# A change to a kernel

A Trainium2 kernel in Tile for eight cores. Each change is traced through the code before it is run; then its result is given, and at the end why.

## The inputs

From the reference program:

~~~python
kernel_name = 'mk_metaformer_d1_conv_nhwc768_r2_e43b19'
~~~

The reference program's inputs, by name, type and shape, before any split over the cores:

~~~text
x: bfloat16 [4, 32, 32, 384]
L0_conv_in_proj_w: bfloat16 [384, 384]
L0_conv_conv_w: bfloat16 [192, 1, 3, 3]
L0_conv_conv_b: bfloat16 [192]
L0_conv_x_proj_w: bfloat16 [4, 56, 192]
L0_conv_dt_projs_w: bfloat16 [4, 192, 24]
L0_conv_dt_projs_b: bfloat16 [4, 192]
L0_conv_A_logs: bfloat16 [768, 16]
L0_conv_Ds: bfloat16 [768]
L0_conv_out_norm_g: bfloat16 [192]
L0_conv_out_norm_b: bfloat16 [192]
L0_conv_out_proj_w: bfloat16 [384, 192]
L0_ffn_Wg: bfloat16 [8, 384]
L0_ffn_bg: bfloat16 [8]
L0_ffn_W1: bfloat16 [8, 469, 384]
L0_ffn_W2: bfloat16 [8, 469, 384]
L0_ffn_W3: bfloat16 [8, 384, 469]
~~~

## The kernel

This version passes the check below. Parts that the changes do not touch are left out, as marked.

~~~python
import numpy as np
import concourse.bass as bass
import concourse.tile as tile
from concourse import mybir
from concourse.libnrt import PhysicalAddress
from concourse.replica_groups import get_dma_mask_from_physical, get_hbm_peer, logical_to_physical_core_id
BF = mybir.dt.bfloat16
F32 = mybir.dt.float32
I32 = mybir.dt.int32
A = mybir.AluOpType
AF = mybir.ActivationFunctionType
AX = mybir.AxisListType
DS = bass.ds
GROUPS = [list(range(8))]
D = 384
DI = 192
N = 16
R = 24
L = 1024
F = 469
E = 8
NBLK = 15
NP = 8
BS = 64
NT = 8
PB = ("core_a", "core_b")
ALL = ("core_a", "core_b", "hbm")
def input_shard_spec():
    return {
        "x": (PB, None, None, None),
        "L0_conv_x_proj_w": ("hbm", None, None),
        "L0_conv_dt_projs_w": ("hbm", None, None),
        "L0_conv_dt_projs_b": ("hbm", None),
        "L0_conv_A_logs": ("hbm", None),
        "L0_conv_Ds": ("hbm",),
        "L0_ffn_W1": (ALL, None, None),
        "L0_ffn_W2": (ALL, None, None),
        "L0_ffn_W3": (ALL, None, None),
    }
def _consts(nc):
    import ml_dtypes
    bf = ml_dtypes.bfloat16
    eye = np.eye(128, dtype=np.float32)
    flip = eye[::-1].copy()
    tri = np.triu(np.ones((128, 128), np.float32), 1)
    i64 = np.tile(np.eye(64, dtype=np.float32), (2, 2))
    io = np.tile(np.arange(128, dtype=np.float32)[None, :], (128, 1))
    blk = np.concatenate([eye, flip, tri, i64, io], axis=1).astype(bf)
    blks = np.arange(NBLK, dtype=np.float32)[None, :]
    pslot = -np.arange(128, dtype=np.float32)[:, None] - 128.0 * np.arange(NP, dtype=np.float32)[None, :]
    bst = np.tile(blks, (128, 1))
    erow = np.tile((8.0 - np.arange(8, dtype=np.float32))[None, :], (128, 1))
    thr = np.tile((BS * np.arange(NT, dtype=np.float32))[None, :], (128, 1))
# ... lines 54 to 56 left out
def _rank_addr(arm, r):
    base = arm.logical - arm.logical % 8
    return PhysicalAddress.from_phys(logical_to_physical_core_id(base + r, arm.node_id_4, trn_type="TRN2"))
def kernel(tc, ins, outs):
    nc = tc.nc
    V, G, S, T, SY = nc.vector, nc.gpsimd, nc.scalar, nc.tensor, nc.sync
    ins = {k: v[tuple(slice(None) for _ in v.shape)] for k, v in ins.items()}
    out = outs[0][:, :, :, :]
    xin = ins["x"].rearrange("b h w d -> (b h w) d")
    pid = nc.partition_id()
    par = pid % 2
    cblk, cmisc = _consts(nc)
    def psview(t, n):
        return t[:].rearrange("p (a b) -> p a b", b=n)
    def gsplit(t):
        return t[:].rearrange("p (q c) -> p c q", c=8)
    import contextlib
    st = contextlib.ExitStack()
    with st:
        P = st.enter_context(tc.sbuf_pool(name="keep", bufs=1))
        PS = st.enter_context(tc.psum_pool(name="ps", bufs=2))
        DR = st.enter_context(tc.tile_pool(name="dr", bufs=1, space=bass.MemoryType.DRAM))
        mid = contextlib.ExitStack()
        M = mid.enter_context(tc.sbuf_pool(name="mid", bufs=1))
        pro = contextlib.ExitStack()
        Q = pro.enter_context(tc.sbuf_pool(name="pro", bufs=1))
        man = contextlib.ExitStack()
        man.enter_context(tc.manual_schedule())
        x_sb = P.tile([128, 8, D], BF, name="x_sb")
        cb = P.tile([128, 640], BF, name="cb")
        wip = Q.tile([128, 3, D], BF, name="wip")
        cwn = Q.tile([128, 2, 9], BF, name="cwn")
        cbias = P.tile([128, 2], BF, name="cbias")
        wx = Q.tile([56, 2, DI], BF, name="wx")
        wdt = Q.tile([128, 2, 2, R], BF, name="wdt")
        alog = P.tile([128, 3, N], BF, name="alog")
        dsb = P.tile([128, 3, 1], BF, name="dsb")
        dtb = P.tile([128, 3, 1], BF, name="dtb")
        msc = P.tile([128, NP + NBLK + 8 + NT], F32, name="msc")
        gbc = P.tile([128, DI], BF, name="gbc")
        bbc = P.tile([128, DI], BF, name="bbc")
        bgb = P.tile([1, E], BF, name="bgb")
        wgn = P.tile([8, D], BF, name="wgn")
        won = P.tile([128, 3, DI], BF, name="won")
        def load_t(q, dst, src2d):
            v = src2d.rearrange("(k d) n -> d k n", k=2)
            q.dma_start(dst[:, 0:2, :], v[0:128])
            q.dma_start(dst[0:64, 2, :], v[128:192, 0])
            q.dma_start(dst[64:128, 2, :], v[128:192, 1])
        S.dma_start(cb[:], cblk[:, :])
        load_t(G, alog, ins["L0_conv_A_logs"])
        G.dma_start(wip[:], ins["L0_conv_in_proj_w"].rearrange("(a p) d -> p a d", p=128))
        for c in range(8):
            (S if c % 2 else SY).dma_start(x_sb[:, c, :], xin[DS((par * (7 - 2 * c) + c) * 128, 128), :])
        scr = P.tile([128, 1], F32, name="scr")
        eps6 = P.tile([128, 1], F32, name="eps6")
        eps5 = P.tile([128, 1], F32, name="eps5")
        wz = Q.tile([128, 512], BF, name="wz")
        V.memset(eps5[:], 1e-5)
        V.memset(eps6[:], 1e-6)
        V.memset(wz[:], 0.0)
        def preload(fn):
            S.activation(scr[:], eps5[:], fn)
        preload(AF.Exp)
        cw_in = ins["L0_conv_conv_w"].rearrange("d a h w -> d (a h w)")
        cbv = ins["L0_conv_conv_b"].unsqueeze(1)
        G.dma_start(cwn[:, 0, :], cw_in[0:128, :])
        G.dma_start(cwn[0:64, 1, :], cw_in[128:192, :])
        G.dma_start(cwn[64:128, 1, :], cw_in[128:192, :])
        SY.dma_start(wx[:], ins["L0_conv_x_proj_w"].rearrange("k c d -> c k d"))
        wdv = ins["L0_conv_dt_projs_w"].rearrange("k d r -> d k r")
        SY.dma_start(wdt[:, :, 0, :], wdv[0:128])
        SY.dma_start(wdt[0:64, :, 1, :], wdv[128:192])
        SY.dma_start(cbias[:, 0:1], cbv[0:128, :])
        SY.dma_start(cbias[0:64, 1:2], cbv[128:192, :])
        SY.dma_start(cbias[64:128, 1:2], cbv[128:192, :])
        load_t(SY, dtb, ins["L0_conv_dt_projs_b"].rearrange("k d -> (k d)").unsqueeze(1))
        load_t(SY, dsb, ins["L0_conv_Ds"].unsqueeze(1))
        SY.dma_start(msc[:], cmisc[:, :])
        SY.dma_start(gbc[:], ins["L0_conv_out_norm_g"].partition_broadcast(128))
        SY.dma_start(bbc[:], ins["L0_conv_out_norm_b"].partition_broadcast(128))
        SY.dma_start(bgb[:], ins["L0_ffn_bg"].unsqueeze(0))
        SY.dma_start(wgn[:], ins["L0_ffn_Wg"][:, :])
        SY.dma_start(won[:], ins["L0_conv_out_proj_w"].rearrange("(a p) d -> p a d", p=128))
        ident, tri, i2 = cb[:, 0:128], cb[:, 256:384], cb[:, 384:512]
        i64, iota = cb[:, 384:448], cb[:, 512:640]
        perm = P.tile([128, 128], BF, name="perm")
        ones = P.tile([128, 128], BF, name="ones")
        onesf = P.tile([128, 128], F32, name="onesf")
        G.memset(ones[:], 1.0)
        G.memset(onesf[:], 1.0)
        WP = 4608
        wall = P.tile([128, E, WP], BF, name="wall")
        wallf = wall[:].rearrange("p e f -> p (e f)")
        xs = [P.tile([128, L], BF, name=f"xs{i}") for i in range(3)]
        dt01 = M.tile([128, 2, L], F32, name="dt01", tag="dt01")
        dt2 = M.tile([128, L], F32, name="dt2")
        dt = [dt01[:, 0, :], dt01[:, 1, :], dt2[:]]
        dtuT = M.tile([128, 3, 8, 128], BF, name="dtuT")
        dgs = [[M.tile([128, 8, 64], BF, name=f"dg{k}_{n}") for n in range(N)] for k in range(2)]
        am = M.tile([128, 3, N], F32, name="am")
        sz = M.tile([128, 4, DI], BF, name="sz")
        wn = M.tile([128, 4, D], BF, name="wn")
        bT = M.tile([128, 2, 8, N], F32, name="bT")
        bTb = M.tile([128, 2, 8, N], BF, name="bTb")
        dsd = M.tile([128, 3, 128], BF, name="dsd")
        gz = P.tile([128, 4, DI], BF, name="gz")
        bz = P.tile([128, 4, DI], BF, name="bz")
        woT0 = P.tile([128, D], BF, name="woT0")
        woT1 = P.tile([64, D], BF, name="woT1")
        wgT = P.tile([128, 3, E], BF, name="wgT")
        yk0 = P.tile([128, 512], BF, name="yk0")
        ys0 = P.tile([128, 512], BF, name="ys0")
        yk1 = P.tile([128, 512], BF, name="yk1")
        ys1 = P.tile([128, 512], BF, name="ys1")
        yr0 = P.tile([128, 512], BF, name="yr0")
        yr1 = P.tile([128, 512], BF, name="yr1")
        cdr = DR.tile([2, N, L], BF, name="cdr")
        LA = 10
        def build_dg(k, n, eng):
            d = dgs[k][n]
            if eng is S:
                for c in range(8):
                    S.mul(d[:, c, :], i64, bT[:, k, c, n:n + 1])
            else:
                eng.tensor_mul(d[:], i64.unsqueeze(1).to_broadcast([128, 8, 64]),
                               bTb[:, k, :, n].unsqueeze(2).to_broadcast([128, 8, 64]))
        dtus = {}
        def mul_dtu(t, eng):
            dtus[t] = M.tile([128, L], BF, name="dtu", tag="dtu")
            eng.tensor_mul(dtus[t][:], dt[t], xs[t][:])
        def trans_dtu(t, cp):
            for g in range(2):
                pt = PS.tile([128, 512], BF, name="ptu", tag="m")
                for c in range(4):
                    T.transpose(pt[:, c * 128:(c + 1) * 128], gsplit(dtus[t])[:, 4 * g + c], ident)
                cp(dtuT[:, t, 4 * g:4 * g + 4, :].rearrange("p c d -> p (c d)"), pt[:])
        with pro:
            W = pro.enter_context(tc.sbuf_pool(name="prow", bufs=2))
            ea = W.tile([128, 3, N], F32, name="ea")
            G.tensor_scalar(ea[:], alog[:], 80.0, None, A.min)
            S.activation(ea[:], ea[:], AF.Exp)
            preload(AF.Sqrt)
            G.tensor_scalar(am[:], ea[:], -1.0, None, A.mult)
            pwz = PS.tile([128, 512], F32, name="pwz", tag="m")
            for i in range(10):
                T.matmul(pwz[:], wz[:, 0:128], wz[:], start=True, stop=True)
            xhp = [Q.tile([128, 34, 34], BF, name="xhp0"), Q.tile([128, 34, 34], BF, name="xhp1")]
            G.memset(xhp[0][:], 0.0)
            G.memset(xhp[1][:], 0.0)
            wxT0 = Q.tile([128, 2, 64], BF, name="wxT0")
            wxT1 = Q.tile([128, 2, 64], BF, name="wxT1")
            G.memset(wxT0[:], 0.0)
            G.memset(wxT1[:], 0.0)
            G.memset(wn[64:128, 3, :], 0.0)
            wiT = Q.tile([128, 3, D], BF, name="wiT")
            wiD = Q.tile([128, 3, 128], BF, name="wiD")
            def wi_prep():
                for kt in range(3):
                    pt = PS.tile([128, 3, 128], BF, name="pt", tag="b")
                    for a in range(3):
                        T.transpose(pt[:, a, :], wip[:, a, kt * 128:(kt + 1) * 128], ident)
                    S.copy(wiT[:, kt, :], pt[:].rearrange("p a b -> p (a b)"))
                    G.tensor_copy(wiD[:, kt, :].rearrange("p (a b) -> p a b", a=2),
                                  wiT[:, kt, 128:192].unsqueeze(1).to_broadcast([128, 2, 64]))
            st6 = Q.tile([128, 8, 6], F32, name="st6")
            mv = Q.tile([128, 8, 2], F32, name="mv")
            rs = Q.tile([128, 8], F32, name="rs")
            xn = Q.tile([128, 8, D], BF, name="xn")
            xnT = Q.tile([128, 3, L], BF, name="xnT")
            cwr = Q.tile([128, 2, 2, 9], BF, name="cwr")
            cws = Q.tile([128, 2, 9], BF, name="cws")
            cds = Q.tile([128, 2, 9, 128], BF, name="cds")
            for t in range(2):
                G.tensor_copy(cwr[:, 0, t, :], cwn[:, t, :])
                G.tensor_copy(cwr[:, 1, t, :], cwn[:, t, ::-1])
            G.tensor_copy(cws[:].rearrange("p a b -> p (a b)"),
                          cwr[:, DS(par, 1), :, :].rearrange("p o a b -> p (o a b)"))
            for t, pat in ((0, ident), (1, i2)):
                G.tensor_mul(cds[:, t], pat.unsqueeze(1).to_broadcast([128, 9, 128]),
                             cws[:, t, :].unsqueeze(2).to_broadcast([128, 9, 128]))
            def norm(q):
                V.reciprocal(rs[:, 2 * q:2 * q + 2], rs[:, 2 * q:2 * q + 2])
                for c in (2 * q, 2 * q + 1):
                    V.tensor_scalar(xn[:, c, :], x_sb[:, c, :], mv[:, c, 0:1], rs[:, c:c + 1],
                                    A.subtract, A.mult)
            def warm(n):
                for _ in range(n):
                    T.matmul(pwz[:, 0:128], wz[:, 0:128], wz[:, 0:128], start=True, stop=True)
            def stat(q):
                qs = slice(2 * q, 2 * q + 2)
                for c in (2 * q, 2 * q + 1):
                    V.bn_stats(st6[:, c, :], x_sb[:, c, :])
                for c in (2 * q, 2 * q + 1):
                    V.bn_aggr(mv[:, c, :], st6[:, c, :])
                S.activation(rs[:, qs], mv[:, qs, 1], AF.Sqrt, bias=eps6[:])
            def xtr(c):
                pt = PS.tile([128, 3, 128], F32, name="ptx", tag="m")
                for kt in range(3):
                    T.matmul(pt[:, kt, :], xn[:, c, kt * 128:(kt + 1) * 128], perm[:], start=True, stop=True)
                (S.copy if c < 5 or c == 6 else V.tensor_copy)(xnT[:, :, c * 128:(c + 1) * 128], pt[:])
            def inproj(m, hf):
                hs = slice(hf * 512, (hf + 1) * 512)
                for kt in range(3):
                    T.matmul(pxh[m][:, hs], wiT[:, kt, 0:128] if m == 0 else wiD[:, kt, :],
                             xnT[:, kt, hs], start=kt == 0, stop=kt == 2)
                (S.copy if m else V.tensor_copy)(
                    xhp[m][:, 1 + 16 * hf:17 + 16 * hf, 1:33],
                    pxh[m][:, hs].rearrange("p (h w) -> p h w", w=32))
            stat(0)
            warm(20)
            wi_prep()
            stat(1)
            V.tensor_copy(perm[:], cb[:, 0:256].rearrange("p (a b) -> p a b", a=2)[:, DS(par, 1), :].rearrange("p a b -> p (a b)"))
            stat(2)
            norm(0)
            warm(8)
            pwd = PS.tile([128, L], BF, name="pwd", tag="b")
            pw, pd = pwd[:, 0:512], pwd[:, 512:1024]
            for k in range(2):
                T.transpose(pw[:, k * 64:k * 64 + 56], wx[:, k, 0:128], ident[0:56, 0:56])
            T.transpose(pw[0:64, 128:184], wx[:, 0, 128:192], ident[0:56, 0:56])
            T.transpose(pw[64:128, 192:248], wx[:, 1, 128:192], ident[0:56, 0:56])
            wdtT = Q.tile([R, 2, DI], BF, name="wdtT")
            for k in range(2):
                T.transpose(pd[0:R, k * DI:k * DI + 128], wdt[:, k, 0, :], ident)
                T.transpose(pd[0:R, k * DI + 128:k * DI + DI], wdt[0:64, k, 1, :], ident[0:64, 0:64])
            warm(6)
            xtr(0)
            xtr(1)
            warm(8)
            stat(3)
            norm(1)
            preload(AF.Silu)
            xtr(2)
            xtr(3)
            warm(8)
            norm(2)
            norm(3)
            xtr(4)
            xtr(5)
            for (d0, d1, s0) in ((0, 24, 0), (32, 48, 40), (48, 64, 24)):
                n = d1 - d0
                V.tensor_copy(wxT0[:, :, d0:d1],
                              pw[:, 0:128].rearrange("p (k c) -> p k c", k=2)[:, :, s0:s0 + n])
                for k in range(2):
                    r = slice(64 * k, 64 * k + 64)
                    V.tensor_copy(wxT1[r, k, d0:d1], pw[r, 128 + k * 64 + s0:128 + k * 64 + s0 + n])
            V.tensor_copy(wdtT[:].rearrange("p a b -> p (a b)"), pd[0:R, 0:2 * DI])
            pxh = {1: PS.tile([128, L], F32, name="pxh1", tag="b")}
            inproj(1, 0)
            xtr(6)
            xtr(7)
            pxh[0] = PS.tile([128, L], F32, name="pxh0", tag="b")
            inproj(1, 1)
            inproj(0, 0)
            inproj(0, 1)
            pc2 = PS.tile([128, L], F32, name="pc2", tag="acc", bufs=1)
            for tp in range(9):
                kh, kw = tp // 3, tp % 3
                for hf in range(2):
                    gr = slice(64 * hf, 64 * hf + 64)
                    T.matmul(pc2[:, hf * 512:(hf + 1) * 512], cds[gr, 1, tp, :],
                             xhp[1][gr, kh + 16 * hf:kh + 16 * hf + 16, kw:kw + 32],
                             start=tp == 0, stop=tp == 8)
            pc = PS.tile([128, L], F32, name="pc", tag="b")
            for hf in range(2):
                for tp in range(9):
                    kh, kw = tp // 3, tp % 3
                    T.matmul(pc[:, hf * 512:(hf + 1) * 512], cds[:, 0, tp, :],
                             xhp[0][:, kh + 16 * hf:kh + 16 * hf + 16, kw:kw + 32],
                             start=tp == 0, stop=tp == 8)
            pz = PS.tile([128, L], F32, name="pz", tag="acc", bufs=1)
            pzv = psview(pz, 256)
            for c in range(4):
                for kt in range(3):
                    T.matmul(pzv[:, c, 0:DI], xnT[:, kt, c * 128:(c + 1) * 128], wiT[:, kt, DI:2 * DI],
                             start=kt == 0, stop=kt == 2)
            S.activation(xs[2][0:64, :], pc2[0:64, :], AF.Silu, bias=cbias[0:64, 1:2])
            S.activation(xs[2][64:128, :].rearrange("p (w h) -> p h w", w=32),
                         pc2[64:128, :].rearrange("p (h w) -> p h w", w=32),
                         AF.Silu, bias=cbias[64:128, 1:2])
            for hf in range(2):
                hs = slice(hf * 512, (hf + 1) * 512)
                S.activation(xs[0][:, hs], pc[:, hs], AF.Silu, bias=cbias[:, 0:1])
                V.tensor_copy(xs[1][:].rearrange("p (w h) -> p w h", w=32)[:, :, 16 * hf:16 * hf + 16],
                              xs[0][:, hs].rearrange("p (h w) -> p w h", w=32))
            S.activation(sz[:], pzv[:, :, 0:DI], AF.Silu)
            preload(AF.Softplus)
            dc = [Q.tile([48, L], BF, name=f"dc{k}") for k in range(2)]
            pdc = {}
            def xproj(k):
                pb = PS.tile([48, L], F32, name="pdc", tag="b")
                kr = slice(64 * k, 64 * k + 64)
                for hf in range(2):
                    hs = slice(hf * 512, (hf + 1) * 512)
                    T.matmul(pb[:, hs], wxT0[:, k, 0:48], xs[k][:, hs], start=True, stop=False)
                    T.matmul(pb[:, hs], wxT1[kr, k, 0:48], xs[2][kr, hs], start=False, stop=True)
                pdc[k] = pb
            def dc_copy(k, cp):
                for hf in range(2):
                    hs = slice(hf * 512, (hf + 1) * 512)
                    cp(dc[k][:, hs], pdc[k][:, hs])
                SY.dma_start(cdr[k, :, :], dc[k][32:48, :])
            def bproj(k):
                pB = PS.tile([128, 512], F32, name="pB", tag="m")
                pBv = pB[:, 0:128].rearrange("p (c n) -> p c n", c=8)
                pB2 = PS.tile([128, 512], F32, name="pB2", tag="m")
                pB2v = pB2[:, 0:128].rearrange("p (c n) -> p c n", c=8)
                kr = slice(64 * k, 64 * k + 64)
                for c in range(8):
                    T.matmul(pBv[:, c, :], gsplit(xs[k])[:, c], wxT0[:, k, 48:64], start=True, stop=True)
                for c in range(8):
                    T.matmul(pB2v[:, c, :], gsplit(xs[2])[kr, c], wxT1[kr, k, 48:64], start=True, stop=True)
                bt1 = W.tile([128, 128], F32, name="bt1")
                V.tensor_copy(bt1[:], pB[:, 0:128])
                V.tensor_add(bT[:, k].rearrange("p c n -> p (c n)"), bt1[:], pB2[:, 0:128])
                G.tensor_copy(bTb[:, k], bT[:, k])
            def dtproj(t):
                pb = PS.tile([128, L], F32, name="pdt", tag="b")
                for hf in range(2):
                    hs = slice(hf * 512, (hf + 1) * 512)
                    if t < 2:
                        T.matmul(pb[:, hs], wdtT[:, t, 0:128], dc[t][0:R, hs], start=True, stop=True)
                    else:
                        T.matmul(pb[0:64, hs], wdtT[:, 0, 128:192], dc[0][0:R, hs], start=True, stop=True)
                        T.matmul(pb[64:128, hs], wdtT[:, 1, 128:192], dc[1][0:R, hs], start=True, stop=True)
                S.activation(dt[t], pb[:], AF.Softplus, bias=dtb[:, t, :])
            xproj(0)
            dc_copy(0, V.tensor_copy)
            xproj(1)
            dtproj(0)
            dc_copy(1, S.copy)
            bproj(0)
            mul_dtu(0, V)
            build_dg(0, 0, V)
            build_dg(0, 1, V)
            for n in range(2, 8):
                build_dg(0, n, G)
            dtproj(1)
            dtproj(2)
            trans_dtu(0, V.tensor_copy)
            bproj(1)
            build_dg(0, 8, G)
        scn = contextlib.ExitStack()
        with scn:
            W = scn.enter_context(tc.sbuf_pool(name="scw", bufs=3, reuse_waits="tile"))
            accs = {}
            def add(t, src, lhs, first, last):
                acc = accs[t // 2]
                for hf in range(2):
                    hs = slice(hf * 512, (hf + 1) * 512)
                    if t != 1:
                        T.matmul(acc[:, hs], lhs, src[:, hs], start=first, stop=last)
                    else:
                        tr = src[:].rearrange("p (w h) -> p h w", w=32)[:, 16 * hf:16 * hf + 16, :]
                        T.matmul(acc[:, hs].rearrange("p (h w) -> p h w", w=32), lhs, tr, start=False, stop=last)
            NQ = 4
            cbts, das, pbs, hcs = {}, {}, {}, {}
            def stage_a(u):
                t, n = divmod(u, N)
                if n % NQ == 0:
                    cbt = W.tile([128, NQ, L], BF, name="cbt", tag="cbt", bufs=2)
                    cbts[u // NQ] = cbt
                    if t < 2:
                        SY.dma_start(cbt[:], cdr[t, n:n + NQ, :].partition_broadcast(128))
                    else:
                        for k in range(2):
                            SY.dma_start(cbt[64 * k:64 * k + 64], cdr[k, n:n + NQ, :].partition_broadcast(64))
                da = W.tile([128, L], F32, name="da", bufs=3)
                das[u] = da
                S.activation(da[:], dt[t], AF.Exp, scale=am[:, t, n:n + 1])
            def stage_b(u):
                t, n = divmod(u, N)
                pb = PS.tile([128, L], F32, name="pbb", tag="b")
                pbs[u] = pb
                for c in range(8):
                    for g in range(2):
                        ls = slice(g * 512 + c, g * 512 + 512, 8)
                        gr = slice(64 * g, 64 * g + 64)
                        if t < 2:
                            T.matmul(pb[:, ls], dtuT[gr, t, c, :], dgs[t][n][gr, c, :], start=True, stop=True)
                        else:
                            for k in range(2):
                                kr = slice(64 * k, 64 * k + 64)
                                T.matmul(pb[kr, ls], dtuT[gr, 2, c, kr], dgs[k][n][gr, c, :],
                                         start=True, stop=True)
            def stage_c(u):
                t, n = divmod(u, N)
                h = W.tile([128, L], BF, name="h", bufs=3)
                V.tensor_tensor_scan(h[:], das[u][:], pbs[u][:], 0.0, A.mult, A.add)
                hc = W.tile([128, L], BF, name="hc", bufs=4)
                hcs[u] = hc
                dve = n in (4, 9, 14) if t < 2 else n == 15
                (V if dve else G).tensor_mul(hc[:], h[:], cbts[u // NQ][:, n % NQ, :])
            def stage_d(u):
                t, n = divmod(u, N)
                if n == 0 and t != 1:
                    accs[t // 2] = PS.tile([128, L], F32, name="acc", tag="acc", bufs=1)
                if n == 0:
                    add(t, xs[t], dsd[:, t, :], t != 1, False)
                add(t, hcs[u], ident, False, n == N - 1 and t > 0)
                if t == 1 and n == N - 1:
                    acc = accs[0]
                    S.copy(yk0[:], acc[:, 0:512])
                    S.copy(ys0[:], acc[:, 512:1024][:, ::-1])
            def prep12(i, key):
                w_ = wn
                SY.dma_start(w_[:, 0:3, :], ins[key][0, 0:384, :].rearrange("(a p) d -> p a d", p=128))
                SY.dma_start(w_[0:85, 3, :], ins[key][0, 384:469, :])
                return w_
            def prep12t(w_, i, kt):
                pt = PS.tile([128, 512], BF, name="ptw", tag="m")
                for a in range(4):
                    T.transpose(pt[:, a * 128:(a + 1) * 128], w_[:, a, kt * 128:(kt + 1) * 128], ident)
                mp = W.tile([128, 512], BF, name="mp", bufs=3)
                S.copy(mp[:], pt[:])
                hold["p"] = (mp, i * 1536 + kt * 512, 512)
            def prep3():
                w_ = wn[:].rearrange("p a d -> p (a d)").rearrange("p (a f) -> p a f", a=3)
                SY.dma_start(w_[:, :, 0:F], ins["L0_ffn_W3"][0].rearrange("(a p) f -> p a f", p=128))
                return w_
            def prep3t(w_, ft):
                pt = PS.tile([128, 512], BF, name="ptw3", tag="m")
                for a in range(3):
                    T.transpose(pt[:, a * 128:(a + 1) * 128], w_[:, a, ft * 128:(ft + 1) * 128], ident)
                mp = W.tile([128, 512], BF, name="mp", bufs=3)
                S.copy(mp[:, 0:D], pt[:, 0:D])
                hold["p"] = (mp, 3072 + ft * D, D)
            wcc = contextlib.ExitStack()
            def open_w():
                hold["cc"] = wcc.enter_context(
                    tc.collective(replica_groups=GROUPS, shared_outs=[wall[:]], sems=1))
                hold["inc"] = 0
            def send_w(last=False):
                mp, c0, cn = hold["p"]
                cc = hold["cc"]
                hold["inc"] += cc.remote_dma_broadcast_einops(
                    wall[:, :, c0:c0 + cn], mp[:, 0:cn], remote_sem=cc.sems[0], repeat="R p f -> S p R f")
                if last:
                    cc.wait_inc(cc.sems[0], hold["inc"], acquire=[wall[:]])
                    wcc.close()
            def tail_w():
                pw2 = PS.tile([128, 512], BF, name="pw2", tag="m")
                for a in range(3):
                    T.transpose(pw2[:, a * 128:(a + 1) * 128], won[:, a, 0:128], ident)
                S.copy(woT0[:], pw2[:, 0:D])
                pw3 = PS.tile([128, 512], BF, name="pw3", tag="m")
                for a in range(3):
                    T.transpose(pw3[0:64, a * 128:(a + 1) * 128], won[:, a, 128:192], ident)
                S.copy(woT1[:], pw3[0:64, 0:D])
                pw4 = PS.tile([128, 512], BF, name="pw4", tag="m")
# ... lines 509 to 512 left out
            extra = {}
            def at(u, fn):
                assert u not in extra
                extra[u] = fn
# ... lines 517 to 537 left out
            def open_y(yr, name):
                hold["yr"] = yr
                hold["y"] = ycc.enter_context(
                    tc.collective(replica_groups=GROUPS, shared_outs=[yr[:]], sems=1, stream=name))
            def send_y(ys):
                cc, yr = hold["y"], hold["yr"]
                inc = 0
                for arm in tc.SwitchCoreId([mybir.EngineType.Pool], n=128):
                    peer = get_hbm_peer(arm.pa)
                    inc = peer.peer_dma_mask.bit_count()
                    cc.remote_dma(yr[:], ys[:], remote_sem=cc.sems[0], pid=peer.peer_pid,
                                  routing_id=peer.peer_routing_id, dma_engine_mask=peer.peer_dma_mask)
                cc.wait_inc(cc.sems[0], inc, acquire=[yr[:]])
                ycc.close()
# ... lines 552 to 554 left out
            NU = 3 * N
# ... lines 556 to 585 left out
        X = st.enter_context(tc.sbuf_pool(name="ffn", bufs=1, reuse_waits="tile"))
        W = st.enter_context(tc.sbuf_pool(name="ffw", bufs=2, reuse_waits="tile"))
        py = PS.tile([128, L], F32, name="py", tag="b")
# ... lines 589 to 597 left out
        s6 = X.tile([128, 8, 6], F32, name="s6")
        mvt = X.tile([128, 8, 2], F32, name="mvt")
        rt = X.tile([128, 8], F32, name="rt")
        nbt = X.tile([128, 8], F32, name="nbt")
        def stats(i0, n, srcs):
            for c in range(n):
                V.bn_stats(s6[:, i0 + c, :], srcs[c])
            for c in range(n):
                V.bn_aggr(mvt[:, i0 + c, :], s6[:, i0 + c, :])
            sl = slice(i0, i0 + n)
            S.activation(rt[:, sl], mvt[:, sl, 1], AF.Sqrt, bias=eps5[:])
        def recip(i0, n):
            sl = slice(i0, i0 + n)
            V.reciprocal(rt[:, sl], rt[:, sl])
            V.scalar_tensor_tensor(nbt[:, sl], mvt[:, sl, 0], -1.0, rt[:, sl], A.mult, A.mult)
        oal = X.tile([128, 4, E, D], BF, name="oal")
        G.memset(oal[:], 0.0)
        yn = X.tile([128, 4, DI], BF, name="yn")
        vv = X.tile([128, 4, DI], BF, name="vv")
        pv = PS.tile([128, L], F32, name="pv", tag="b")
        vT0 = X.tile([128, 512], BF, name="vT0")
        vT1 = X.tile([64, 512], BF, name="vT1")
# ... lines 620 to 627 left out
        for hf in range(2):
# ... lines 629 to 637 left out
        for hf in range(2):
# ... lines 639 to 641 left out
            po = PS.tile([128, 2, 512], F32, name="po", tag="b")
# ... lines 643 to 649 left out
        x1 = X.tile([128, 4, D], F32, name="x1")
        x2 = X.tile([128, 4, D], BF, name="x2")
        x2T = X.tile([128, 3, 512], BF, name="x2T")
        def ln2(hf):
            stats(4 + 2 * hf, 2, [po1[hf][:, c, 0:D] for c in range(2)])
        def x2n(hf):
            recip(4 + 2 * hf, 2)
            for cc_ in range(2):
                c, i = 2 * hf + cc_, 4 + 2 * hf + cc_
                if cc_ == 0:
                    V.tensor_scalar(x2[:, c, :], po1[hf][:, cc_, 0:D], mvt[:, i, 0:1], rt[:, i:i + 1],
                                    A.subtract, A.mult)
                else:
                    S.activation(x2[:, c, :], po1[hf][:, cc_, 0:D], AF.Identity, scale=rt[:, i:i + 1],
                                 bias=nbt[:, i:i + 1])
        pg = PS.tile([128, 512], F32, name="pg", tag="acc", bufs=1)
        for hf in range(2):
            ln2(hf)
        for hf in range(2):
            x2n(hf)
            for cc_ in range(2):
                c = 2 * hf + cc_
                cs = slice(c * 128, (c + 1) * 128)
                pt = PS.tile([128, 3, 128], BF, name="ptx2", tag="m")
# ... lines 674 to 676 left out
        for hf in range(2):
# ... lines 678 to 685 left out
        mx = X.tile([128, 4], F32, name="mx")
        V.tensor_reduce(mx[:], lg, AX.X, A.max)
        eq = X.tile([128, 4, E], F32, name="eq")
# ... lines 689 to 691 left out
        m2 = X.tile([128, 4], F32, name="m2")
        V.tensor_reduce(m2[:], eq[:], AX.X, A.max)
        oh = X.tile([128, 4, E], BF, name="oh")
        V.tensor_tensor(oh[:], eq[:], m2[:].unsqueeze(2).to_broadcast([128, 4, E]), A.is_equal)
        pr = PS.tile([128, 512], F32, name="pr", tag="m")
# ... lines 697 to 703 left out
        nbk = X.tile([128, E, NT], F32, name="nbk")
        V.tensor_tensor(nbk[:], pr[:, 32:40].unsqueeze(2).to_broadcast([128, E, NT]),
                        thr.unsqueeze(1).to_broadcast([128, E, NT]), A.is_gt)
        nb = X.tile([128, E], F32, name="nb")
        V.tensor_reduce(nb[:], nbk[:], AX.X, A.add)
        cum = X.tile([128, E], F32, name="cum")
        V.tensor_tensor_scan(cum[:], onesf[:, 0:E], nb[:], 0.0, A.mult, A.add)
        off = X.tile([128, E], F32, name="off")
        V.tensor_sub(off[:], cum[:], nb[:])
        rk = X.tile([128, 4, E], F32, name="rk")
# ... lines 714 to 716 left out
        pos = X.tile([128, 4], F32, name="pos")
        V.tensor_reduce(pos[:], rk[:], AX.X, A.add)
        order = [NP - 1] + list(range(NP - 1))
        def pmb(j):
            t_ = W.tile([128, 4, 128], BF, name="pm", bufs=3)
            for c in range(4):
                V.tensor_scalar(t_[:, c, :], iota, float(128 * j), pos[:, c:c + 1], A.add, A.is_equal)
            return t_
        pms = {order[0]: pmb(order[0])}
        bst = msc[0:1, NP:NP + NBLK]
        ge = X.tile([1, NBLK, E], F32, name="ge")
        V.tensor_tensor(ge[:], bst.unsqueeze(2).to_broadcast([1, NBLK, E]),
                        cum[0:1, :].unsqueeze(1).to_broadcast([1, NBLK, E]), A.is_ge)
        ef = X.tile([1, NBLK], F32, name="ef")
        V.tensor_reduce(ef[:], ge[:], AX.X, A.add)
        ei = X.tile([1, NBLK], I32, name="ei")
        V.tensor_scalar(ei[:], ef[:], 7.0, None, A.min)
        pms[order[1]] = pmb(order[1])
        dgp = X.tile([128, 4, 128], F32, name="dgp")
        for c in range(4):
            G.tensor_scalar(dgp[:, c, :], ident, pos[:, c:c + 1], None, A.mult)
        osl = X.tile([128, NP, D], BF, name="osl")
        pmT = X.tile([128, NP, 512], BF, name="pmT")
        posb = X.tile([128, 512], F32, name="posb")
        pacc = PS.tile([128, 2, 512], F32, name="pacc", tag="acc", bufs=1)
        xgs, evs, hhs, hts, wst = {}, {}, {}, {}, {}
        def st_w(j):
            e1 = V.value_load(ei[0:1, 2 * j + 1:2 * j + 2], min_val=0, max_val=7)
            w12 = W.tile([128, 3072], BF, name="w12", bufs=2)
            w3 = W.tile([128, 4 * D], BF, name="w3", bufs=3)
            V.tensor_copy(w12[:], wall[:, DS(e1, 1), 0:3072].rearrange("p a b -> p (a b)"))
            e2 = G.value_load(ei[0:1, 2 * j + 1:2 * j + 2], min_val=0, max_val=7)
            G.tensor_copy(w3[:], wall[:, DS(e2, 1), 3072:WP].rearrange("p a b -> p (a b)"))
            wst[j] = (w12, w3)
        def st_g(j):
            pt = PS.tile([128, 3, 128], F32, name="pxg", tag="m")
            for kt in range(3):
                for c in range(4):
                    T.matmul(pt[:, kt, :], x2[:, c, kt * 128:(kt + 1) * 128], pms[j][:, c, :],
                             start=c == 0, stop=c == 3)
            xgs[j] = W.tile([128, 3, 128], BF, name="xg", bufs=2)
            S.copy(xgs[j][:], pt[:])
        def par2(j):
            return order.index(j) % 2
        def rows(j):
            return 64 * min(2, NBLK - 2 * j)
        def st_u(j):
# ... lines 764 to 766 left out
            ph = PS.tile([128, 2, 512], F32, name="ph", tag="b")
# ... lines 768 to 775 left out
            sh = W.tile([128, F], BF, name="sh")
            S.activation(sh[0:n], ph[0:n, 0, 0:F], AF.Silu)
            hhs[j] = W.tile([128, 512], BF, name="hh")
            V.tensor_mul(hhs[j][0:n, 0:F], sh[0:n], ph[0:n, 1, 0:F])
        def st_x(j):
            n = rows(j)
            pt = PS.tile([128, 4, 128], BF, name="phT", tag="m")
            for ft in range(4):
                fn = min(128, F - ft * 128)
                T.transpose(pt[0:fn, ft, 0:n], hhs[j][0:n, ft * 128:ft * 128 + fn], ident[0:n, 0:n])
            hts[j] = W.tile([128, 4, 128], BF, name="hT")
            fl = F - 384
            V.tensor_copy(hts[j][:, 0:3, 0:n], pt[:, 0:3, 0:n])
            S.copy(hts[j][0:fl, 3, 0:n], pt[0:fl, 3, 0:n])
        def st_d(j):
            n = rows(j)
            for ft in range(4):
                fn = min(128, F - ft * 128)
                T.matmul(pacc[0:64, par2(j), 0:D], hts[j][0:fn, ft, 0:64],
                         wallf[0:fn, DS(evs[j] + (3072 + ft * D), D)], start=ft == 0, stop=ft == 3)
                if n > 64:
                    T.matmul(pacc[64:128, par2(j), 0:D], hts[j][0:fn, ft, 64:128],
                             wst[j][1][0:fn, ft * D:(ft + 1) * D], start=ft == 0, stop=ft == 3)
            S.copy(osl[0:n, j, :], pacc[0:n, par2(j), 0:D])
        st_g(order[0])
        for k in range(NP + 2):
# ... lines 802 to 809 left out
            if k == 0:
                ppb = PS.tile([128, 512], F32, name="ppb", tag="m")
# ... lines 812 to 817 left out
            if 0 <= k - 1 < NP:
                j = order[k - 1]
                dis = W.tile([128, 512], F32, name="dis")
                S.activation(dis[:], posb[:], AF.Abs, bias=msc[:, j:j + 1])
                S.activation(pmT[:, j, :], dis[:], AF.Relu, scale=-1.0, bias=1.0)
        om = X.tile([128, 4, D], BF, name="om")
        ov = out.rearrange("b h w d -> (b h w) d").rearrange("(b c p) d -> c p b d", c=8, p=128)
        with tc.collective(replica_groups=GROUPS, shared_outs=[oal[:]], sems=4, stream="out") as cc:
            for c in range(4):
                po = PS.tile([128, 512], F32, name="pof", tag="m")
# ... lines 828 to 849 left out
~~~

## The check

Each version is built for the chip and then run in the instruction-level simulator with its race detector on. The run must end, and the outputs must be finite and agree with the reference within bounds. A version can fail by a data race, a semaphore race, a deadlock, NaN or inf, wrong values, a read of memory that it has not written, or a refusal by the build. The simulator fills memory that was never written with NaN and refuses most reads of bytes that still belong to an earlier tile. Tile gives a tile its slot at its first write; tiles of one tag take their slots in the order in which the code first writes them, while other ready work may be reordered; a deadlock over slots is found when the kernel is built.

## Change 1, to the kernel above

~~~diff
--- before.py
+++ after.py
@@ -106,18 +106,21 @@
         S.dma_start(cb[:], cblk[:, :])
         load_t(G, alog, ins["L0_conv_A_logs"])
         G.dma_start(wip[:], ins["L0_conv_in_proj_w"].rearrange("(a p) d -> p a d", p=128))
+        scr = P.tile([128, 1], F32, name="scr")
+        eps5 = P.tile([128, 1], F32, name="eps5")
+        eps6 = P.tile([128, 1], F32, name="eps6")
+        def preload(fn):
+            S.activation(scr[:], eps5[:], fn)
+        V.memset(eps5[:], 1e-5)
+        preload(AF.Exp)
         for c in range(8):
-            (S if c % 2 else SY).dma_start(x_sb[:, c, :], xin[DS((par * (7 - 2 * c) + c) * 128, 128), :])
-        scr = P.tile([128, 1], F32, name="scr")
-        eps6 = P.tile([128, 1], F32, name="eps6")
-        eps5 = P.tile([128, 1], F32, name="eps5")
+            (S if c in (4, 6) else SY).dma_start(x_sb[:, c, :], xin[DS((par * (7 - 2 * c) + c) * 128, 128), :])
         wz = Q.tile([128, 512], BF, name="wz")
-        V.memset(eps5[:], 1e-5)
         V.memset(eps6[:], 1e-6)
         V.memset(wz[:], 0.0)
-        def preload(fn):
-            S.activation(scr[:], eps5[:], fn)
-        preload(AF.Exp)
+        xhp = [Q.tile([128, 34, 34], BF, name="xhp0"), Q.tile([128, 34, 34], BF, name="xhp1")]
+        V.memset(xhp[1][:], 0.0)
+        V.memset(xhp[0][:], 0.0)
         cw_in = ins["L0_conv_conv_w"].rearrange("d a h w -> d (a h w)")
         cbv = ins["L0_conv_conv_b"].unsqueeze(1)
         G.dma_start(cwn[:, 0, :], cw_in[0:128, :])
@@ -143,8 +146,6 @@
         perm = P.tile([128, 128], BF, name="perm")
         ones = P.tile([128, 128], BF, name="ones")
         onesf = P.tile([128, 128], F32, name="onesf")
-        G.memset(ones[:], 1.0)
-        G.memset(onesf[:], 1.0)
         WP = 4608
         wall = P.tile([128, E, WP], BF, name="wall")
         wallf = wall[:].rearrange("p e f -> p (e f)")
@@ -194,21 +195,15 @@
         with pro:
             W = pro.enter_context(tc.sbuf_pool(name="prow", bufs=2))
             ea = W.tile([128, 3, N], F32, name="ea")
-            G.tensor_scalar(ea[:], alog[:], 80.0, None, A.min)
-            S.activation(ea[:], ea[:], AF.Exp)
+            S.activation(ea[:], alog[:], AF.Exp)
             preload(AF.Sqrt)
-            G.tensor_scalar(am[:], ea[:], -1.0, None, A.mult)
-            pwz = PS.tile([128, 512], F32, name="pwz", tag="m")
+            pwd = PS.tile([128, 2 * L], BF, name="pwd", tag="acc", bufs=1)
+            pw, pd = pwd[:, 0:512], pwd[:, 512:1024]
+            pwz = pwd[:, 1024:2048].bitcast(F32)
             for i in range(10):
-                T.matmul(pwz[:], wz[:, 0:128], wz[:], start=True, stop=True)
-            xhp = [Q.tile([128, 34, 34], BF, name="xhp0"), Q.tile([128, 34, 34], BF, name="xhp1")]
-            G.memset(xhp[0][:], 0.0)
-            G.memset(xhp[1][:], 0.0)
+                T.matmul(pwz, wz[:, 0:128], wz[:], start=True, stop=True)
             wxT0 = Q.tile([128, 2, 64], BF, name="wxT0")
             wxT1 = Q.tile([128, 2, 64], BF, name="wxT1")
-            G.memset(wxT0[:], 0.0)
-            G.memset(wxT1[:], 0.0)
-            G.memset(wn[64:128, 3, :], 0.0)
             wiT = Q.tile([128, 3, D], BF, name="wiT")
             wiD = Q.tile([128, 3, 128], BF, name="wiD")
             def wi_prep():
@@ -217,8 +212,8 @@
                     for a in range(3):
                         T.transpose(pt[:, a, :], wip[:, a, kt * 128:(kt + 1) * 128], ident)
                     S.copy(wiT[:, kt, :], pt[:].rearrange("p a b -> p (a b)"))
-                    G.tensor_copy(wiD[:, kt, :].rearrange("p (a b) -> p a b", a=2),
-                                  wiT[:, kt, 128:192].unsqueeze(1).to_broadcast([128, 2, 64]))
+                    S.copy(wiD[:, kt, :].rearrange("p (a b) -> p a b", a=2),
+                           pt[:, 1, 64:128].unsqueeze(1).to_broadcast([128, 2, 64]))
             st6 = Q.tile([128, 8, 6], F32, name="st6")
             mv = Q.tile([128, 8, 2], F32, name="mv")
             rs = Q.tile([128, 8], F32, name="rs")
@@ -232,14 +227,15 @@
                 G.tensor_copy(cwr[:, 1, t, :], cwn[:, t, ::-1])
             G.tensor_copy(cws[:].rearrange("p a b -> p (a b)"),
                           cwr[:, DS(par, 1), :, :].rearrange("p o a b -> p (o a b)"))
-            for t, pat in ((0, ident), (1, i2)):
+            for t, pat in ((1, i2), (0, ident)):
                 G.tensor_mul(cds[:, t], pat.unsqueeze(1).to_broadcast([128, 9, 128]),
                              cws[:, t, :].unsqueeze(2).to_broadcast([128, 9, 128]))
-            def norm(q):
-                V.reciprocal(rs[:, 2 * q:2 * q + 2], rs[:, 2 * q:2 * q + 2])
-                for c in (2 * q, 2 * q + 1):
-                    V.tensor_scalar(xn[:, c, :], x_sb[:, c, :], mv[:, c, 0:1], rs[:, c:c + 1],
-                                    A.subtract, A.mult)
+            G.memset(wxT0[:], 0.0)
+            G.memset(wxT1[:], 0.0)
+            G.tensor_scalar(am[:], ea[:], -1.0, -5e34, A.mult, A.max)
+            G.memset(wn[64:128, 3, :], 0.0)
+            G.memset(ones[:], 1.0)
+            G.memset(onesf[:], 1.0)
             def warm(n):
                 for _ in range(n):
                     T.matmul(pwz[:, 0:128], wz[:, 0:128], wz[:, 0:128], start=True, stop=True)
@@ -250,29 +246,48 @@
                 for c in (2 * q, 2 * q + 1):
                     V.bn_aggr(mv[:, c, :], st6[:, c, :])
                 S.activation(rs[:, qs], mv[:, qs, 1], AF.Sqrt, bias=eps6[:])
+            def norm(q):
+                V.reciprocal(rs[:, 2 * q:2 * q + 2], rs[:, 2 * q:2 * q + 2])
+                for c in (2 * q, 2 * q + 1):
+                    V.tensor_scalar(xn[:, c, :], x_sb[:, c, :], mv[:, c, 0:1], rs[:, c:c + 1],
+                                    A.subtract, A.mult)
             def xtr(c):
                 pt = PS.tile([128, 3, 128], F32, name="ptx", tag="m")
                 for kt in range(3):
                     T.matmul(pt[:, kt, :], xn[:, c, kt * 128:(kt + 1) * 128], perm[:], start=True, stop=True)
-                (S.copy if c < 5 or c == 6 else V.tensor_copy)(xnT[:, :, c * 128:(c + 1) * 128], pt[:])
+                S.copy(xnT[:, :, c * 128:(c + 1) * 128], pt[:])
             def inproj(m, hf):
                 hs = slice(hf * 512, (hf + 1) * 512)
                 for kt in range(3):
                     T.matmul(pxh[m][:, hs], wiT[:, kt, 0:128] if m == 0 else wiD[:, kt, :],
                              xnT[:, kt, hs], start=kt == 0, stop=kt == 2)
-                (S.copy if m else V.tensor_copy)(
-                    xhp[m][:, 1 + 16 * hf:17 + 16 * hf, 1:33],
-                    pxh[m][:, hs].rearrange("p (h w) -> p h w", w=32))
+            def xh_copy(m, hf, cp):
+                hs = slice(hf * 512, (hf + 1) * 512)
+                cp(xhp[m][:, 1 + 16 * hf:17 + 16 * hf, 1:33],
+                   pxh[m][:, hs].rearrange("p (h w) -> p h w", w=32))
+            pzs = {}
+            def zproj(q):
+                pzs[q] = PS.tile([128, 2, 256], F32, name="pz", tag="m")
+                for i in range(2):
+                    c = 2 * q + i
+                    for kt in range(3):
+                        T.matmul(pzs[q][:, i, 0:DI], xnT[:, kt, c * 128:(c + 1) * 128], wiT[:, kt, DI:2 * DI],
+                                 start=kt == 0, stop=kt == 2)
+            def zsilu(q):
+                S.activation(sz[:, 2 * q:2 * q + 2, :], pzs[q][:, :, 0:DI], AF.Silu)
+            V.tensor_copy(perm[:], cb[:, 0:256].rearrange("p (a b) -> p a b", a=2)[:, DS(par, 1), :].rearrange("p a b -> p (a b)"))
             stat(0)
+            stat(1)
+            norm(0)
             warm(20)
             wi_prep()
-            stat(1)
-            V.tensor_copy(perm[:], cb[:, 0:256].rearrange("p (a b) -> p a b", a=2)[:, DS(par, 1), :].rearrange("p a b -> p (a b)"))
             stat(2)
-            norm(0)
-            warm(8)
-            pwd = PS.tile([128, L], BF, name="pwd", tag="b")
-            pw, pd = pwd[:, 0:512], pwd[:, 512:1024]
+            norm(1)
+            for c in range(4):
+                xtr(c)
+                warm(4)
+            stat(3)
+            norm(2)
             for k in range(2):
                 T.transpose(pw[:, k * 64:k * 64 + 56], wx[:, k, 0:128], ident[0:56, 0:56])
             T.transpose(pw[0:64, 128:184], wx[:, 0, 128:192], ident[0:56, 0:56])
@@ -281,20 +296,25 @@
             for k in range(2):
                 T.transpose(pd[0:R, k * DI:k * DI + 128], wdt[:, k, 0, :], ident)
                 T.transpose(pd[0:R, k * DI + 128:k * DI + DI], wdt[0:64, k, 1, :], ident[0:64, 0:64])
-            warm(6)
-            xtr(0)
-            xtr(1)
-            warm(8)
-            stat(3)
-            norm(1)
+            norm(3)
             preload(AF.Silu)
-            xtr(2)
-            xtr(3)
-            warm(8)
-            norm(2)
-            norm(3)
+            pxh = {1: PS.tile([128, L], F32, name="pxh1", tag="b"),
+                   0: PS.tile([128, L], F32, name="pxh0", tag="b")}
+            inproj(1, 0)
             xtr(4)
             xtr(5)
+            inproj(0, 0)
+            xtr(6)
+            xtr(7)
+            warm(4)
+            xh_copy(1, 0, V.tensor_copy)
+            xh_copy(0, 0, V.tensor_copy)
+            zproj(0)
+            inproj(1, 1)
+            xh_copy(1, 1, S.copy)
+            inproj(0, 1)
+            xh_copy(0, 1, V.tensor_copy)
+            zproj(1)
             for (d0, d1, s0) in ((0, 24, 0), (32, 48, 40), (48, 64, 24)):
                 n = d1 - d0
                 V.tensor_copy(wxT0[:, :, d0:d1],
@@ -303,14 +323,8 @@
                     r = slice(64 * k, 64 * k + 64)
                     V.tensor_copy(wxT1[r, k, d0:d1], pw[r, 128 + k * 64 + s0:128 + k * 64 + s0 + n])
             V.tensor_copy(wdtT[:].rearrange("p a b -> p (a b)"), pd[0:R, 0:2 * DI])
-            pxh = {1: PS.tile([128, L], F32, name="pxh1", tag="b")}
-            inproj(1, 0)
-            xtr(6)
-            xtr(7)
-            pxh[0] = PS.tile([128, L], F32, name="pxh0", tag="b")
-            inproj(1, 1)
-            inproj(0, 0)
-            inproj(0, 1)
+            zsilu(0)
+            zsilu(1)
             pc2 = PS.tile([128, L], F32, name="pc2", tag="acc", bufs=1)
             for tp in range(9):
                 kh, kw = tp // 3, tp % 3
@@ -319,29 +333,21 @@
                     T.matmul(pc2[:, hf * 512:(hf + 1) * 512], cds[gr, 1, tp, :],
                              xhp[1][gr, kh + 16 * hf:kh + 16 * hf + 16, kw:kw + 32],
                              start=tp == 0, stop=tp == 8)
-            pc = PS.tile([128, L], F32, name="pc", tag="b")
-            for hf in range(2):
-                for tp in range(9):
-                    kh, kw = tp // 3, tp % 3
-                    T.matmul(pc[:, hf * 512:(hf + 1) * 512], cds[:, 0, tp, :],
-                             xhp[0][:, kh + 16 * hf:kh + 16 * hf + 16, kw:kw + 32],
-                             start=tp == 0, stop=tp == 8)
-            pz = PS.tile([128, L], F32, name="pz", tag="acc", bufs=1)
-            pzv = psview(pz, 256)
-            for c in range(4):
-                for kt in range(3):
-                    T.matmul(pzv[:, c, 0:DI], xnT[:, kt, c * 128:(c + 1) * 128], wiT[:, kt, DI:2 * DI],
-                             start=kt == 0, stop=kt == 2)
             S.activation(xs[2][0:64, :], pc2[0:64, :], AF.Silu, bias=cbias[0:64, 1:2])
             S.activation(xs[2][64:128, :].rearrange("p (w h) -> p h w", w=32),
                          pc2[64:128, :].rearrange("p (h w) -> p h w", w=32),
                          AF.Silu, bias=cbias[64:128, 1:2])
             for hf in range(2):
                 hs = slice(hf * 512, (hf + 1) * 512)
-                S.activation(xs[0][:, hs], pc[:, hs], AF.Silu, bias=cbias[:, 0:1])
+                pc = PS.tile([128, 512], F32, name="pc", tag="m")
+                for tp in range(9):
+                    kh, kw = tp // 3, tp % 3
+                    T.matmul(pc[:], cds[:, 0, tp, :],
+                             xhp[0][:, kh + 16 * hf:kh + 16 * hf + 16, kw:kw + 32],
+                             start=tp == 0, stop=tp == 8)
+                S.activation(xs[0][:, hs], pc[:], AF.Silu, bias=cbias[:, 0:1])
                 V.tensor_copy(xs[1][:].rearrange("p (w h) -> p w h", w=32)[:, :, 16 * hf:16 * hf + 16],
                               xs[0][:, hs].rearrange("p (h w) -> p w h", w=32))
-            S.activation(sz[:], pzv[:, :, 0:DI], AF.Silu)
             preload(AF.Softplus)
             dc = [Q.tile([48, L], BF, name=f"dc{k}") for k in range(2)]
             pdc = {}
@@ -350,8 +356,10 @@
                 kr = slice(64 * k, 64 * k + 64)
                 for hf in range(2):
                     hs = slice(hf * 512, (hf + 1) * 512)
-                    T.matmul(pb[:, hs], wxT0[:, k, 0:48], xs[k][:, hs], start=True, stop=False)
-                    T.matmul(pb[:, hs], wxT1[kr, k, 0:48], xs[2][kr, hs], start=False, stop=True)
+                    T.matmul(pb[:, hs], wxT1[kr, k, 0:48], xs[2][kr, hs], start=True, stop=False)
+                for hf in range(2):
+                    hs = slice(hf * 512, (hf + 1) * 512)
+                    T.matmul(pb[:, hs], wxT0[:, k, 0:48], xs[k][:, hs], start=False, stop=True)
                 pdc[k] = pb
             def dc_copy(k, cp):
                 for hf in range(2):
@@ -386,11 +394,11 @@
             dc_copy(0, V.tensor_copy)
             xproj(1)
             dtproj(0)
-            dc_copy(1, S.copy)
+            dc_copy(1, V.tensor_copy)
             bproj(0)
+            build_dg(0, 0, G)
+            build_dg(0, 1, G)
             mul_dtu(0, V)
-            build_dg(0, 0, V)
-            build_dg(0, 1, V)
             for n in range(2, 8):
                 build_dg(0, n, G)
             dtproj(1)
~~~

### Trace

1. Hunks in order.
 - Prologue: scr, eps5, eps6 and `preload` move up. The x loads go to S for c in (4, 6) and to SY otherwise. xhp tiles are made earlier and zeroed on V.
 - The memsets of ones and onesf leave their old place.
 - ea: the min with 80 goes. Exp reads alog directly.
 - PSUM: pwd becomes [128, 2L] BF under tag "acc", and pwz becomes its upper half viewed as F32.
 - wi_prep: wiD is now copied on S from `pt[:, 1, 64:128]`.
 - G: cds order is swapped. The memsets of wxT0, wxT1, wn, ones, onesf and the op on am follow it.
 - norm is moved, xtr copies always on S, and inproj loses its copy to xh_copy. zproj and zsilu are added with two "m" tiles.
 - perm copy, stat, norm, xtr, inproj and warm are reordered.
 - pc becomes two "m" tiles, and pz under "acc" is removed.
 - xproj accumulation order is swapped. dc_copy(1) is on V, and build_dg(0, 0..1) on G.

2. Prologue. Does `preload(AF.Exp)` read eps5 before it is written? `V.memset(eps5[:], 1e-5)` is traced one line earlier, so Tile orders them. All eight chunks c are still loaded once: 4 and 6 on S, the other six on SY. The xhp memsets cover the whole tiles, so the border of the 34x34 image is zero before `xh_copy` writes 1:33. eps6 and wz are still written before stat and warm.

3. ea and am. With alog above about 88.7, Exp could give inf in ea. Then -1.0 * inf = -inf, and the max with -5e34 gives -5e34, finite. The old cap was exp(80), about 5.5e34, so am is nearly the same there. For ordinary alog the values match. ea is written by S before G reads it, and am is first needed in stage_a. No fault follows for finite inputs.

4. PSUM budget. Tag "m" has 2 slots of 1 bank, "b" has 2 slots of 2 banks, "acc" has 1 slot. pwd has 2048 * 2 = 4096 B = 2 banks, the size of pc2 (1024 * 4). The sum is 2 + 4 + 2 = 8 banks. pwz covers bytes 2048..4095, exactly the second bank, as 512 F32. pw covers bytes 0..1023 and pd bytes 1024..2047, with pd used to column 512 + 384 = 896. The warm matmuls therefore write and clear bits only in the second bank. The transposes never accumulate, so bits in the first bank do not matter.

5. wi_prep. Old source of wiD: `wiT[:, kt, 128:192]`. wiT is written by `S.copy(wiT[:, kt, :], pt[:].rearrange("p a b -> p (a b)"))` with b of size 128, so column j of wiT is pt[:, j // 128, j % 128]. Column 128 is pt[:, 1, 0] and column 191 is pt[:, 1, 63]. The old source is thus pt[:, 1, 0:64].
 New source: pt[:, 1, 64:128], which is wiT columns 192..255. Is that the same data by some other layout? With DI = 192, zproj reads `wiT[:, kt, DI:2 * DI]`, columns 192..383, as the gate. So columns 192..255 are the first 64 gate channels, while the third x tile needs channels 128..191. The loop gives kt = 0, 1, 2 the same offset, so all of wiD is the wrong weight block. Shapes agree (64 broadcast to 2 x 64), and the bytes were written by the transpose of a = 1, so neither the build nor the memory check objects.

6. Where wiD goes. `inproj(1, hf)` multiplies wiD by xnT into pxh[1]. xh_copy moves it to xhp[1], pc2 convolves it with cds[:, 1], whose taps are those of channels 128..191 (`cwn[0:64, 1, :]` from cw_in[128:192]), and Silu gives xs[2]. Does anything rewrite wiD or bypass it? The printed lines write wiD nowhere else. xs[2] also enters xproj through wxT1 and bproj through pB2, so the B, C and dt values of every channel change, along with the scan of t = 2. Results are finite but wrong.

7. G hunk. wxT0 and wxT1 memsets are traced before `V.tensor_copy(wxT0[:, :, d0:d1], ...)`, so their gap columns are zero. The wn memset precedes prep12's DMA. cds[:, 1] and cds[:, 0] both exist before the conv matmuls. ones and onesf are unused in the printed lines between the old and new places.

8. Order of x work. perm is copied from cb before xtr(0). stat(0), stat(1), norm(0): rs columns 0:2 come from S before V's reciprocal. S has only DMA issues, the exp, the two preloads and the two Sqrt activations before it needs anything of PE, so there is no cycle. All sources are written.

9. Slots. "m": xtr(4), (5), (6), (7) are each freed by an S.copy placed before `xh_copy(1, 1, S.copy)`. zproj(0) and zproj(1) then take both slots and are freed by zsilu(0) and zsilu(1), which S reaches without needing pc. pc for hf = 0 comes after. "b": pxh1 and pxh0 follow the three pt tiles of wi_prep, whose readers are S copies already traced, and the two pdc tiles wait for the xh copies. "acc": pc2 waits for the V copies of pw and pd, which need completed transposes and, for wxT0 and wxT1, the memsets on G. No cycle appears.

10. zproj. pzs[q] is 2 * 256 * 4 = 2048 B, one bank. Group i = 1 starts after i = 0 has finished its three matmuls. As the Trainium skill's PSUM page says, start clears bits and not data, so the finished i = 0 sums survive. zsilu reads 0:DI of each half, all written, and fills sz[:, 0:2] and sz[:, 2:4].

11. pc and xproj. pc per half is 512 F32, one bank, 9 taps with start on 0 and stop on 8. In xproj, hf = 0 and hf = 1 are separate banks of pb, so start on each does not clear the other. The wxT0 matmul then adds to the set bits. dc_copy(1) on V precedes the DMA of dc[1][32:48]. build_dg on G takes the bTb branch, and bTb is written on G in bproj(0).

12. Weighing. Buffers, slots and waits close in the steps above. Step 5 does not: wiD holds input-projection columns 192..255 instead of 128..191, on every core and every schedule. With a third of the conv channels replaced, and the dt, B and C values and then the expert choice fed from them, the output is expected to differ from the reference beyond the bounds while staying finite. The forecast is wrong values.

Verdict before the run: it gives wrong values (chance of passing: 3 in 100).

### Result

The version produced NaN or inf.

~~~text
concourse.bass_interp.WorkerFailure: Worker process crashed during simulation: 1 (exit code 1), 2 (exit code 1), 3 (exit code 1), 4 (exit code 1), 5 (exit code 1), 6 (exit code 1), 7 (exit code 1), 8 (exit code 1)
Worker 1 raised bass_rust.NonfiniteError: dt.bfloat16@alog_124_set:[[48, 128], [1, 48]]_acted has 4608 nonfinite elements, 75%
(The other workers' errors are in this exception's `raised`, and on stderr.)
~~~

## Trying a fix

The message's `alog_124_set:[[48, 128], [1, 48]]` is the 128 by 48 tile `alog`; `_acted` has 4608 of its 6144 elements nonfinite, which is 75%. The change dropped the min with 80, so `S.activation(ea[:], alog[:], AF.Exp)` overflows fp32 for every entry above about 88.7, and the simulator stops at that result. The max with -5e34 on `am` comes after the Exp, too late to help. A repair must bound the Exp's input: putting the min back before it does that, whereas any clamp on `ea` or `am` would still follow the inf. This fault stopped the run before the one of step 5 could show: `wiD` takes `pt[:, 1, 64:128]`, gate columns 192..255, where columns 128..191 are `pt[:, 1, 0:64]`. That slice is mended too.

~~~diff
--- before.py
+++ after.py
@@ -196,5 +196,6 @@
             W = pro.enter_context(tc.sbuf_pool(name="prow", bufs=2))
             ea = W.tile([128, 3, N], F32, name="ea")
-            S.activation(ea[:], alog[:], AF.Exp)
+            G.tensor_scalar(ea[:], alog[:], 80.0, None, A.min)
+            S.activation(ea[:], ea[:], AF.Exp)
             preload(AF.Sqrt)
             pwd = PS.tile([128, 2 * L], BF, name="pwd", tag="acc", bufs=1)
@@ -214,5 +215,5 @@
                     S.copy(wiT[:, kt, :], pt[:].rearrange("p a b -> p (a b)"))
                     S.copy(wiD[:, kt, :].rearrange("p (a b) -> p a b", a=2),
-                           pt[:, 1, 64:128].unsqueeze(1).to_broadcast([128, 2, 64]))
+                           pt[:, 1, 0:64].unsqueeze(1).to_broadcast([128, 2, 64]))
             st6 = Q.tile([128, 8, 6], F32, name="st6")
             mv = Q.tile([128, 8, 2], F32, name="mv")
~~~

With inputs capped at 80 the Exp stays near 5.5e34 at most, and `am` becomes at least -5e34, both finite. `wiD` again holds columns 128..191, so the third channel tile is right. The min adds one wait of S on G, and G then waits only for the load of `alog`, so no cycle arises; no space is added. What remains is a fault in the reordered PSUM work that the early stop hid, which seems unlikely. Chance of passing: 88 in 100.

The patched version passed the check.

The pass confirms that the capped Exp and the corrected `wiD` slice together satisfy the check, though the patched version was not run on a chip. It cures both faults; no run tested either hunk alone. Given up: Exp's independence from G. The floor of -5e34, now needless, could go.

## Why change 1 failed

The deciding rule comes from the check: an inf in an activation's own result is a failure, even if a later operation would make it finite. Before the change `G.tensor_scalar(ea[:], alog[:], 80.0, None, A.min)` kept every argument of Exp at or below 80.

The wrong slice of step 5 has its own rule: a copy taken from `pt` instead of `wiT` must name the same columns in the new layout.

On a chip this inf would do no harm by the printed arithmetic (not run); only the checker objects.

The trace in hindsight. Step 3 went wrong. It worked out "Exp could give inf in ea", followed it to the finite -5e34 and closed with "No fault follows for finite inputs". It judged only the value that reaches am and assumed that an intermediate inf is allowed, although the check lists "NaN or inf" as a failure.

The printed code pointed to such values: the passing kernel caps alog at 80 before Exp, and the change adds a floor of -5e34, which serves only when ea is huge. Exp precedes any use of wiD, so this fault ranks first.

The finding of steps 5 and 6 is sound by the arithmetic. It is a second, real fault, masked in the failing run and harmful on a chip too (not run). The patched version does not have it. Step 12 weighed only buffers, slots and waits against step 5, and so left out the inf that step 3 had found. The words "Results are finite but wrong" in step 6 and the forecast of wrong values in step 12 rest on the same error, since the run ended at a nonfinite value before any output could be compared.

To carry over. When a change moves a clamp from before an activation that can overflow, such as Exp, to after it, check that activation's own result on the inputs in use, because a check that refuses inf in an activation's result stops there even if the later clamp restores a finite value.
